# A change to a kernel

A Trainium2 kernel in raw Bass. Each change is traced through the code before it is run; then its result is given, and at the end why.

## The inputs

The reference program's inputs, by name, type and shape:

~~~text
x: float32 [4, 512, 512]
ctx_1024: float32 [4, 512, 256]
L0_attn_w_q: float32 [512, 512]
L0_attn_w_k: float32 [512, 512]
L0_attn_w_v: float32 [512, 512]
L0_attn_w_o: float32 [512, 512]
L0_xattn_in_proj_w: float32 [512, 256]
L0_xattn_conv_w: float32 [512, 4]
L0_xattn_conv_b: float32 [512]
L0_xattn_x_proj_w: float32 [48, 512]
L0_xattn_dt_proj_w: float32 [512, 16]
L0_xattn_dt_proj_b: float32 [512]
L0_xattn_A_log: float32 [512, 16]
L0_xattn_D: float32 [512]
L0_ffn_router_w: float32 [8, 512]
L0_ffn_w_gate: float32 [8, 352, 512]
L0_ffn_w_up: float32 [8, 352, 512]
L0_ffn_w_down: float32 [8, 512, 352]
~~~

## The kernel

This version passes the check below. Parts that the changes do not touch are left out, as marked.

~~~python
from contextlib import ExitStack
import concourse.bass as bass
from concourse import mybir
P = 128
NB, S, E = 4, 512, 512
KT = E // P
TOK = NB * S
TT = TOK // P
TB = S // P
HD, HG = 32, 4
NG = 4
NST = 16
DCX = 256
KC = DCX // P
DC = 4
# ... lines 16 to 20 left out
FK = 3
FL = FI - 2 * P
# ... lines 23 to 29 stand in the diff
KB = 1024
W_UP = 16.0
CHUNKS = 3 * NE
# ... lines 33 to 38 left out
I32 = mybir.dt.int32
# ... lines 40 to 59 left out
class Chain:
    def __init__(self, eng, sem):
        self.eng, self.sem, self.done, self.at, self.n, self.per = eng, sem, 0, 0, 0, None
    def turn(self, i, per):
        self.at, self.n, self.per = i * per + self.done, 0, per
# ... lines 65 to 67 left out
        self.at = self.done
    def mark(self, ins):
        ins.then_inc(self.sem, 1)
        self.n += 1
        if self.per is None:
            self.done, self.at, self.n = self.done + 1, self.done + 1, 0
        return self.at + self.n
    def link(self, ins):
        self.eng.wait_ge(self.sem, self.mark(ins))
def apart(eng, steps):
    eng.sem_inc(steps, 1)
def decoder_layer(nc, x, ctx_t, w_attn_t, in_w_t, ssm_par, xp_t, dt_w_t, router_t, wg_t, wu_t, wd_t,
                  k_square, k_sel, k_shift, k_head, k_route, out):
    x_tok = x.rearrange("b (t p) c -> b p t c", p=P)
    with ExitStack() as ctx:
        base = (nc.sbuf_base + 63) // 64 * 64
        def at(name, offset, shape, dt):
            return nc.alloc_sbuf_tensor_at(name, shape, dt, offset=base + int(offset))
        def psum(name, shape, dt):
            return ctx.enter_context(nc.psum_tensor(name, shape, dt))
        def sem(name):
            return ctx.enter_context(nc.semaphore(name))
        o = 0
        def take(name, shape, dt, size):
            nonlocal o
            t = at(name, o, shape, dt)
            o += size
            return t
# ... lines 96 to 124 left out
        w_stage = at("w_stage", 88 * KB, [P, 4, KT, E], F32)
        in_w = at("in_w", 126 * KB, [P, KC, E], F32)
        k_st = at("k_st", 126 * KB, [P, 2, HG, S], F16)
# ... lines 128 to 134 stand in the diff
        j_q = at("j_q", 136 * KB, [P, TB, E], BF16)
        j_qT = at("j_qT", 140 * KB, [P, KT, S], BF16)
        j_m = at("j_m", 144 * KB, [P, 2, E], F32)
        j_g = at("j_g", 144 * KB, [P, E], F32)
        xa = at("xa", 152 * KB, [P, TT, E], F32)
# ... lines 140 to 145 left out
        onesF = take("onesF", [P, P], F32, 512)
# ... lines 147 to 166 left out
        mx = take("mx", [P, TB, HG], F32, 64)
        mhl = take("mhl", [P, TB, 2 * HG], BF16, 64)
# ... lines 169 to 175 stand in the diff
        assert o <= 198 * KB + 256, o / KB
        xd = at("xd", 199 * KB, [XR, TOK], F32)
        j_n = at("j_n", 199 * KB, [P, 2, E], F32)
        j_nT = at("j_nT", 203 * KB, [P, 2, E], F32)
        c_sq = at("c_sq", 84 * KB, [P, 4, P], F32)
        c_shift = at("c_shift", 199 * KB, [P, HG, P], F32)
# ... lines 182 to 188 stand in the diff
        e_xT = at("e_xT", 140 * KB + 64, [P, 2, 2, E], F16)
        e_s = at("e_s", 144 * KB + 64, [P, 2, FI], F32)
# ... lines 191 to 197 stand in the diff
        lg = at("lg", 198 * KB + 256, [P, TT, NE], F32)
        o = ro
        pr = take("pr", [P, TT, NE], F32, 512)
        m16 = take("m16", [P, TT], F32, 64)
        z16 = take("z16", [P, TT], F32, 64)
        top8 = take("top8", [P, TT, 8], F32, 512)
        ix8 = take("ix8", [P, TT, 8], U32, 512)
        ixf = take("ixf", [P, 2, TT], F32, 128)
# ... lines 206 to 211 left out
        smat = take("smat", [P, TT, NE], F32, 512)
        sx = take("sx", [P, TT, NE], F32, 512)
# ... lines 214 to 224 stand in the diff
        c_route = at("c_route", 145 * KB, [P, TT * NE + NE * TT + TILES * NE], F32)
        cmp = at("cmp", 148 * KB, [P, TILES, NE], F32)
        of_e = at("of_e", 148 * KB, [P, TILES, NE + 1], F32)
# ... lines 228 to 230 left out
        tile_no = c_route[:, 2 * TT * NE:].rearrange("p (j e) -> p j e", e=NE)
        bank = [psum(f"bank{i}", [P, 512], F32) for i in range(8)]
        ps_misc, ps_sc, ps_o, ps_y, ps_du, ps_dA = bank[0], bank[1:3], [bank[0], bank[3]], bank[4], bank[5], bank[6:8]
# ... lines 234 to 246 stand in the diff
        f_stats, f_rstd, f_centred, f_quant, f_tr, f_trev, f_diag, f_row, f_rowev = map(
            sem, ("f_stats", "f_rstd", "f_centred", "f_quant", "f_tr", "f_trev", "f_diag", "f_row", "f_rowev"))
        f_in, f_inev, f_conv, f_silu, f_xd, f_xdev, f_tap = map(
            sem, ("f_in", "f_inev", "f_conv", "f_silu", "f_xd", "f_xdev", "f_tap"))
        d_rows = [sem("d_rows0"), sem("d_rows1")]
        d_B = [sem(f"d_B{s}") for s in range(NBB)]
        d_C = [sem(f"d_C{s}") for s in range(NCC)]
        dt_ps, dt_abs, dt_exp, dt_u1, dt_ln, dt_relu, dt_done, du_done = map(
            sem, ("dt_ps", "dt_abs", "dt_exp", "dt_u1", "dt_ln", "dt_relu", "dt_done", "du_done"))
        dA_done, dBu_pool, dBu_dve, dup_done, scan_done, hC_done, y_acc, y_ev, Du_done = map(
            sem, ("dA_done", "dBu_pool", "dBu_dve", "dup_done", "scan_done", "hC_done", "y_acc",
                  "y_ev", "Du_done"))
        q_ps, q_ev, k_ps, k_ev, v_ps, v_ev, s_ps, max_done, mhl_done, mT_ps, mT_ev = map(
            sem, ("q_ps", "q_ev", "k_ps", "k_ev", "v_ps", "v_ev", "s_ps", "max_done", "mhl_done",
                  "mT_ps", "mT_ev"))
        q_hi, q_lo, k_hi, k_lo, d_q, d_k = map(sem, ("q_hi", "q_lo", "k_hi", "k_lo", "d_q", "d_k"))
        d_parts, sp_steps = sem("d_parts"), sem("sp_steps")
        st_ps, exp_done, pv_done, o_ev, dtw_ev = map(sem, ("st_ps", "exp_done", "pv_done", "o_ev", "dtw_ev"))
        main_done = sem("main_done")
        d_jx, j_used, j_quant, j_tr, j_trev, j_proj, j_x1, j_stats, j_rstd, j_silu, j_zt, j_gate = map(
            sem, ("d_jx", "j_used", "j_quant", "j_tr", "j_trev", "j_proj", "j_x1", "j_stats", "j_rstd",
# ... lines 268 to 276 stand in the diff
        hi_done, w_split, e_hi, a_hi = map(sem, ("hi_done", "w_split", "e_hi", "a_hi"))
        e_tr, e_trev, e_g, e_silu, e_act, e_at, e_atev, e_d, e_dev = map(
            sem, ("e_tr", "e_trev", "e_g", "e_silu", "e_act", "e_at", "e_atev", "e_d", "e_dev"))
        vf_ones = sem("vf_ones")
        r_at, r_empty = sem("r_at"), sem("r_empty")
        id_done, y_home = sem("id_done"), sem("y_home")
        d_out = [sem(f"d_out{i}") for i in range(4)]
# ... lines 284 to 295 left out
        def _(sp):
            def load_w(w):
                sp.dma_start(w_stage[:, w], w_attn_t[w].rearrange("(k p) o -> p k o", p=P)).then_inc(d_w[w], 16)
            def load_x(b):
                sp.dma_start(xa[:, b * TB:(b + 1) * TB], x_tok[b]).then_inc(d_x[b], 16)
# ... lines 301 to 312 left out
            for w in range(1, 4):
                load_w(w)
# ... lines 315 to 323 stand in the diff
                sp.dma_start(Cs[n % NCC][:], bc_rows[b, NST + n:NST + n + 1].broadcast_to([P, S])).then_inc(d_C[n % NCC], 16)
            for b in range(NB):
# ... lines 326 to 337 left out
            def parts_out(to, staged):
                sp.dma_start(to, staged[:]).then_inc(d_parts, 16)
# ... lines 340 to 346 stand in the diff
            parts_out(k_parts, parts_b)
            sp.wait_ge(d_parts, 32)
# ... lines 349 to 380 left out
            with sp.Fori(0, TURNS - 1) as it:
                load_turn(it, False)
            load_turn(TURNS - 1, True)
            sp.wait_ge(main_done, 4)
            def load_wd(experts):
# ... lines 386 to 391 stand in the diff
                w, w_t, done = ((wg, wg_t, d_wg), (wu, wu_t, d_wu))[b // 2]
# ... lines 393 to 424 stand in the diff
            pool.sem_inc(hC_done, NCC)
            pool.sem_inc(dBu_pool, NPL)
# ... lines 427 to 432 left out
            def softplus_end(nx, par_, i, part):
# ... lines 434 to 441 left out
                elif part == 3:
                    pool.wait_ge(dt_ln, i)
                    own.link(nc.gpsimd.tensor_tensor(delta[:, par_], delta[:, par_], sp_ab[:], ALU.add))
                    pool.sem_inc(dt_done, 1)
# ... lines 446 to 483 left out
            pool.sem_inc(main_done, 1)
# ... lines 485 to 487 left out
            def rstd_2(b):
                pool.wait_ge(j_stats2, b + 1)
                nc.gpsimd.tensor_tensor(rs2[:, bass.ts(b, TB)], vare[:], halfs[:], ALU.pow).then_inc(j_rstd2, 1)
            rstd_1(0)
            with pool.Fori(0, NB - 1) as b:
# ... lines 493 to 509 stand in the diff
                        pool.wait_ge(d_ey[half], 16 * j)
                    if j and half:
                        pool.sem_inc(y_home, 1)
                    pool.indirect_dma_start(out=out_h, out_offset=bass.IndirectOffsetOnAxis(ap=ids[:, half, j:j + 1], axis=0),
# ... lines 514 to 522 stand in the diff
            own = Chain(act, act_own)
            for free, count in ((exp_done, 1), (y_ev, 1), (f_trev, 2), (f_rowev, 1), (f_inev, 2),
                                (f_xdev, 1), (f_silu, 2), (j_trev, 2), (j_ntev, 2)):
                act.sem_inc(free, count)
            def magnitudes(w):
                act.wait_ge(d_w[w], 16)
                own.link(nc.scalar.activation(f_junk[:], w_stage[:, w], ACT.Abs, accum_out=wstat[:, 0, w:w + 1]))
                act.sem_inc(wabs_done, 1)
            magnitudes(0)
            def take_in(b, g):
                act.wait_ge(f_in, b * NG + g + 1)
                nc.scalar.activation(f_xp[:, g, DC - 1:], bank[3 + g % 2][:], ACT.Copy).then_inc(f_inev, 1)
            def first_tap(b, g):
                act.wait_ge(f_inev, b * NG + g + 3)
                act.wait_ge(f_silu, b * NG + g + 1)
                nc.scalar.activation(f_cv[:, g % 2], f_xp[:, g, 0:S], ACT.Identity, bias=par[:, g, DC:DC + 1],
                                     scale=par[:, g, 0:1]).then_inc(f_tap, 1)
# ... lines 540 to 542 left out
            def take_xd(b):
                act.wait_ge(f_xd, b + 1)
                nc.scalar.activation(xd[:, bass.ts(b, S)], bank[5][0:XR, :], ACT.Copy).then_inc(f_xdev, 1)
            def front(b, before):
# ... lines 547 to 551 left out
                for t in range(TB):
                    nc.scalar.activation(f_xc[:, t], xa[:, b * TB + t], ACT.Identity,
                                         bias=nmean[:, t:t + 1]).then_inc(f_centred, 1)
# ... lines 555 to 566 left out
                for t in range(TB):
                    act.wait_ge(f_tr, b * TB + t + 1)
                    nc.scalar.activation(xqT[:, :, bass.ds(b * S + t * P, P)],
                                         bank[t % 2].bitcast(BF16)[:, 0:E].rearrange("p (k c) -> p k c", k=KT),
                                         ACT.Copy).then_inc(f_trev, 1)
# ... lines 572 to 574 left out
                nc.scalar.activation(scale_row[:, bass.ts(b, S)], bank[2][:], ACT.Copy).then_inc(f_rowev, 1)
# ... lines 576 to 581 left out
            def softplus_mid(g, i, to, part):
                if part == 0:
                    act.wait_ge(dt_ps, i)
                    nc.scalar.activation(du[:, to], ps_misc[:], ACT.Relu, bias=par[:, g, dtb:dtb + 1]).then_inc(dt_relu, 1)
                    nc.scalar.activation(sp_ab[:], ps_misc[:], ACT.Abs, bias=par[:, g, dtb:dtb + 1]).then_inc(dt_abs, 1)
                elif part == 1:
                    act.wait_ge(dt_abs, i)
                    nc.scalar.activation(sp_ex[:], sp_ab[:], ACT.Exp, scale=-1.0).then_inc(dt_exp, 1)
                elif part == 2:
                    act.wait_ge(dt_exp, i)
                    nc.scalar.activation(sp_u1[:], sp_ex[:], ACT.Copy, bias=1.0).then_inc(dt_u1, 1)
# ... lines 593 to 597 left out
            own.link(nc.scalar.activation(negA[:], par[:, :, DC + 3:], ACT.Exp))
            own.link(nc.scalar.activation(negA[:], negA[:], ACT.Copy, scale=-1.0))
# ... lines 600 to 606 stand in the diff
            act.wait_ge(k_ev, 1)
            nc.scalar.activation(parts_b[:, 0], pT[:, 1], ACT.Copy).then_inc(k_hi, 1)
            nc.scalar.activation(dt_wc[:], dt_w[:, P:2 * P], ACT.Copy).then_inc(dtw_ev, 1)
            act.wait_ge(dt_done, 1)
            for n in range(2):
                nc.scalar.activation(ps_dA[n][:], delta[:, 0], ACT.Exp, scale=negA[:, 0, n:n + 1]).then_inc(dA_done, 1)
            act.wait_ge(du_done, 1)
            act.wait_ge(f_xdev, NB + 1)
            nc.scalar.activation(ps_du[:], du[:, 0], ACT.Copy).then_inc(dup_done, 1)
            def y_home(it):
                act.wait_ge(y_acc, it * NST + NST + NHC)
                apart(act, act_steps)
                nc.scalar.activation(uy[:, it], ps_y[:], ACT.Copy).then_inc(y_ev, 1)
            def turn(it, first):
                b, g = it // NG, it % NG
                for n in range(NST):
# ... lines 623 to 627 left out
                    nc.scalar.activation(ps_dA[(n + 2) % NDA][:], delta[:, nx % 2], ACT.Exp,
                                         scale=negA[:, nx % NG, (n + 2) % NST:(n + 2) % NST + 1]).then_inc(dA_done, 1)
                    if n == DT_STEP:
                        act.wait_ge(pv_done, it * 16 + NPT)
                        apart(act, act_steps)
                        nc.scalar.activation(pT[:, 2], uy[:, it], ACT.Identity,
                                             scale=par[:, g, DC + 2:DC + 3]).then_inc(Du_done, 1)
# ... lines 635 to 638 left out
                    if n == NST - 2:
# ... lines 640 to 642 left out
                        nc.scalar.activation(ps_du[:], du[:, (it + 1) % 2], ACT.Copy).then_inc(dup_done, 1)
                    if n == Q_STEP + 1:
# ... lines 645 to 647 left out
                        nc.scalar.activation(parts[:, 0], pT[:, 0], ACT.Copy).then_inc(q_hi, 1)
# ... lines 649 to 652 left out
                    if n == MT_STEP:
# ... lines 654 to 657 left out
                        for t in range(TB):
                            ins = nc.scalar.activation(vf[:, t, :, 0:HD],
# ... lines 660 to 687 left out
            def gate(b, t):
                nc.scalar.activation(j_z[:, t], xa[:, b * TB + t], ACT.Silu, bias=nmean[:, t:t + 1],
                                     scale=rstd[:, t:t + 1]).then_inc(j_silu, 1)
            def norm(b):
                act.wait_ge(j_nm2, b * 2 + 2)
                def norm_back(t):
                    act.wait_ge(j_nt, b * TB + t + 3)
                    nc.scalar.activation(j_nT[:, t % 2], bank[5 + t % 2][:], ACT.Copy).then_inc(j_ntev, 1)
                for t in range(TB):
                    act.wait_ge(j_nt, b * TB + t + 1)
                    nc.scalar.activation(j_n[:, t % 2], xa[:, b * TB + t], ACT.Identity,
                                         bias=nm2[:, bass.ds(b * TB + t, 1)],
                                         scale=rs2[:, bass.ds(b * TB + t, 1)]).then_inc(j_norm, 1)
# ... lines 701 to 705 left out
            with act.Fori(0, NB - 1) as b:
                act.wait_ge(j_nm2, b * 2 + 1)
# ... lines 708 to 713 left out
            def high_part(c):
                e = c % NE
                if c == 0:
                    act.wait_ge(d_wg, 16 * NE)
                elif c == NE:
                    act.wait_ge(d_wu, 16 * NE)
                if c >= 2:
                    act.wait_ge(w_split, c if c == 2 * NE else c - 1)
                if c < 2 * NE:
                    w, w16 = ((wg, wg16), (wu, wu16))[c // NE]
                    nc.scalar.activation(w16[:, e, 0], w[:, e], ACT.Copy, scale=W_UP).then_inc(hi_done, 1)
                else:
                    act.wait_ge(d_wd[e > 1], 64 if e < 2 else 32 * (NE - 2))
                    nc.scalar.activation(wd16[:, e, 0, 0:FK - 1], wd[:, e, 0:FK - 1], ACT.Copy, scale=W_UP)
                    nc.scalar.activation(wd16[0:FL, e, 0, FK - 1], wd[0:FL, e, FK - 1], ACT.Copy, scale=W_UP).then_inc(hi_done, 1)
            act.wait_ge(j_nm2, NB * 2 - 1)
# ... lines 730 to 732 left out
            high_part(0)
            high_part(1)
            norm(NB - 1)
            high_part(2)
# ... lines 737 to 751 stand in the diff
                nc.scalar.activation(e_xT[:, c, 0], bank[0][:], ACT.Copy).then_inc(e_hi, 1)
            def act_high(j, c):
                act.wait_ge(e_at, j + 3)
                act.wait_ge(e_d, j + 1)
                nc.scalar.activation(e_aT[:, c, 0].rearrange("p f c -> p (f c)"), bank[5][:, 0:FK * P], ACT.Copy).then_inc(a_hi, 1)
            def silu(j, c):
# ... lines 758 to 772 stand in the diff
            act_high(LAST - 1, 1)
            silu(LAST, 0)
            act_high(LAST, 0)
        @block.tensor
        def _(pe):
            mm = nc.tensor.matmul
            for free, count in ((y_acc, NHC), (pv_done, NPT), (j_zt, 1), (j_nt, 2), (e_tr, 2),
                                (e_g, 2), (e_at, 2), (e_d, 2)):
                pe.sem_inc(free, count)
            pe.wait_ge(consts, 3)
            pe.wait_ge(wabs_done, 1)
            mm(bank[6][:, 0:1], onesF[:], wstat[:, 0, 0:1], start=True, stop=True).then_inc(wsum_done, 1)
# ... lines 785 to 998 left out
            pe.wait_ge(r_mask, 1)
            mm(bank[0][:, 0:TT * NE], triB[:], ohB[:].rearrange("p t e -> p (t e)"), start=True, stop=True)
            mm(bank[1][:, 0:TT * NE], onesB[:], ohB[:].rearrange("p t e -> p (t e)"),
               start=True, stop=True).then_inc(r_rank, 1)
            pe.wait_ge(r_at, 1)
# ... lines 1004 to 1013 stand in the diff
                last.then_inc(e_tr, 1)
# ... lines 1015 to 1042 left out
            pe.wait_ge(w_split, CHUNKS)
            gate_up(0, 0, expert(0))
            pe.wait_ge(w_split, CHUNKS + 1)
# ... lines 1046 to 1061 left out
        def _(dve):
            own = Chain(dve, dve_own)
            v = nc.vector
            for free, count in ((scan_done, NDB), (dBu_dve, NDV), (o_ev, 2), (j_x1, 2), (j_gate, 1), (j_used, 1),
                                (j_lgev, 1), (e_trev, 1), (e_act, 2), (e_atev, 1), (e_dev, 2)):
                dve.sem_inc(free, count)
            own.link(v.memset(f_xp[:, :, 0:DC - 1], 0.0))
# ... lines 1069 to 1076 stand in the diff
            v.tensor_copy(maskK[:], c_sq[:, 2])
            v.tensor_copy(triB[:], c_sq[:, 3])
            v.tensor_copy(shift[:], c_shift[:]).then_inc(consts, 1)
            def ternary(ws, sums, w_0):
                r = slice(w_0, w_0 + ws)
                own.link(v.tensor_scalar(wstat[:, 1, r], sums, 1.0 / (E * E), 1e-5, ALU.mult, ALU.max))
                own.link(v.reciprocal(wstat[:, 2, r], wstat[:, 1, r]))
                for w in range(w_0, w_0 + ws):
                    own.link(v.tensor_scalar(w_stage[:, w], w_stage[:, w], wstat[:, 2, w:w + 1], 1.0, ALU.mult, ALU.min))
                    own.link(v.tensor_scalar(w_stage[:, w], w_stage[:, w], -1.0, ROUND, ALU.max, ALU.add))
                    v.tensor_scalar(wT[:, w], w_stage[:, w], ROUND, None, ALU.subtract).then_inc(wt_done, 1)
            def stats_x(b):
                for t in range(TB):
                    own.mark(v.bn_stats(bn6[:, t], xa[:, b * TB + t]))
                dve.wait_ge(dve_own, own.at + own.n)
# ... lines 1092 to 1094 left out
                dve.wait_ge(dve_own, own.at + own.n)
                own.mark(v.tensor_scalar(nmean[:], mv[:, :, 0], -1.0, None, ALU.mult))
                v.tensor_scalar(vare[:], mv[:, :, 1], EPS, None, ALU.add).then_inc(f_stats, 1)
            def quantise_x(b):
# ... lines 1099 to 1106 left out
                for t in range(TB):
                    own.link(v.tensor_scalar(f_xm[:, t], f_xc[:, t], qs[:, t:t + 1], ROUND, ALU.mult, ALU.add))
                    v.tensor_scalar(f_xq[:, t], f_xm[:, t], ROUND, 127.0, ALU.subtract, ALU.min).then_inc(f_quant, 1)
# ... lines 1110 to 1112 left out
            def convolve(b, g):
                dve.wait_ge(f_tap, b * NG + g + 1)
                for j in range(1, DC):
                    ins = v.scalar_tensor_tensor(out=f_cv[:, g % 2], in0=f_xp[:, g, j:j + S], scalar=par[:, g, j:j + 1],
# ... lines 1117 to 1302 left out
            dve.wait_ge(d_route, 16)
            own.link(v.tensor_reduce(m16[:], lg[:], AX, ALU.max))
            v.tensor_tensor(pr[:], lg[:], over_e(m16), ALU.subtract).then_inc(r_c, 1)
            dve.wait_ge(r_exp, 1)
# ... lines 1307 to 1311 left out
            dve.wait_ge(dve_own, own.at)
            for t in range(TT):
                own.mark(v.max_index(ix8[:, t], top8[:, t], pr[:, t]))
            dve.wait_ge(dve_own, own.at)
            own.link(v.tensor_tensor(z16[:], top8[:, :, 0], top8[:, :, 1], ALU.add))
            own.link(v.tensor_scalar(z16[:], z16[:], 1e-20, None, ALU.add))
            own.link(v.reciprocal(m16[:], z16[:]))
            for j in range(2):
                own.mark(v.tensor_tensor(meta[:, :, WEIGHT - E + j], top8[:, :, j], m16[:], ALU.mult))
# ... lines 1321 to 1326 stand in the diff
                                          cnt[:].rearrange("p e t -> p (e t)"), 0.0, ALU.mult, ALU.add))
            own.mark(v.tensor_tensor(cnt[:], incl[:], cnt[:], ALU.subtract))
            own.mark(v.memset(ones8[:], 1.0))
            own.link(v.tensor_scalar(nt[:, 0], incl[:, :, TT - 1], 1.0 / P, 127.0 / 256, ALU.mult, ALU.add))
            own.link(v.tensor_scalar(nt[:, 1], nt[:, 0], ROUND, None, ALU.add))
            own.link(v.tensor_scalar(nt[:, 0], nt[:, 1], ROUND, None, ALU.subtract))
            own.link(v.tensor_tensor_scan(nt[:, 2], ones8[:], nt[:, 0], 0.0, ALU.mult, ALU.add))
            own.link(v.tensor_tensor(nt[:, 3], nt[:, 2], nt[:, 0], ALU.subtract))
            own.link(v.tensor_scalar(nt[:, 3], nt[:, 3], float(P), None, ALU.mult))
            own.link(v.tensor_tensor(smat[:], bank[0][:, 0:TT * NE].rearrange("p (t e) -> p t e", e=NE),
                                     cnt[:].rearrange("p e t -> p t e"), ALU.add))
            own.link(v.tensor_tensor(smat[:], smat[:], nt[:, 3:4].broadcast_to([P, TT, NE]), ALU.add))
# ... lines 1339 to 1361 stand in the diff
            v.tensor_tensor(at_slot[:], iota_p[:, None, :].broadcast_to([P, NE, P]),
                            pos[:, 0, :, None].broadcast_to([P, NE, P]), ALU.is_equal).then_inc(r_at, 1)
            split_weights(2)
            own.mark(v.tensor_tensor(of_e[:], tef[:, :, None].broadcast_to([P, TILES, NE + 1]),
                                     iota_p[:, None, 0:NE + 1].broadcast_to([P, TILES, NE + 1]), ALU.is_equal))
            own.mark(v.tensor_copy(empty_e[:, NE:NE + 1], pad_p[:]))
            dve.wait_ge(r_empty, 1)
# ... lines 1369 to 1375 stand in the diff
            v.memset(e_a[:, :, FI:], 0.0).then_inc(w_split, 1)
# ... lines 1377 to 1398 stand in the diff
                v.scalar_tensor_tensor(out=e_a[:, c, 0:FI], in0=bank[3 + c][:, 0:FI], scalar=1 / W_UP, in1=e_s[:, c],
                                       op0=ALU.mult, op1=ALU.mult).then_inc(e_act, 1)
            def act_low(j, c):
                dve.wait_ge(a_hi, j + 1)
                v.tensor_tensor(e_aT[:, c, 1].rearrange("p f c -> p (f c)"), bank[5][:, 0:FK * P],
                                e_aT[:, c, 0].rearrange("p f c -> p (f c)"), ALU.subtract).then_inc(e_atev, 1)
            def rows_out(j, c, half):
# ... lines 1406 to 1431 stand in the diff
                rows_out(j - 1, (j - 1) % 2, (j - 1) // 2)
            act_low(LAST, 0)
            rows_out(LAST, 0, LAST // 2)
# ... lines 1435 to 1477 left out
~~~

## The check

Each version is built for the chip and then run in the instruction-level simulator with its race detector on. The run must end, and the outputs must be finite and agree with the reference within bounds. A version can fail by a data race, a semaphore race, a deadlock, NaN or inf, wrong values, a read of memory that it has not written, or a refusal by the build. The simulator fills memory that was never written with NaN and refuses most reads of bytes that still belong to an earlier tile.

## Change 1, to the kernel above

~~~diff
--- before.py
+++ after.py
@@ -23,7 +23,7 @@
 TILES = (2 * TOK) // P + NE - 1
 LAST = TILES - 1
 EW = E + 6
-TOKEN, EMPTY, SECOND, WEIGHT = E, E + 2, E + 3, E + 4
+MEAN, DEV, EXPERT, WEIGHT = E, E + 1, E + 2, E + 4
 EH = E // 2
 EPS = 1e-5
 ROUND = 1.5 * 2.0**23
@@ -128,7 +128,6 @@
         xp_w = at("xp_w", 130 * KB, [P, NG, XR], F32)
         dt_w = at("dt_w", 134 * KB, [XR, E], F32)
         parts = at("parts", 86 * KB, [P, 2, S], F16)
-        zeros = at("zeros", 131.75 * KB, [P, EW], F32)
         j_z = at("j_z", 120 * KB, [P, TB, E], F32)
         j_x = at("j_x", 128 * KB, [P, TB, E], F32)
         wT = at("wT", 136 * KB, [P, 4, KT, E], BF16)
@@ -169,7 +168,6 @@
         rden = take("rden", [P, HG, TB], F32, 64)
         nm2 = take("nm2", [P, TT], F32, 64)
         rs2 = take("rs2", [P, TT], F32, 64)
-        slot = take("slot", [P, 2, TT], I32, 128)
         tile_e = take("tile_e", [P, TILES], I32, 192)
         pad_p = take("pad_p", [P, 1], F32, 32)
         rw = take("rw", [P, KT, NE], F32, 128)
@@ -182,7 +180,15 @@
         wg = at("wg", 8.25 * KB, [P, NE, KT, FI], F32)
         wu = at("wu", 52.25 * KB, [P, NE, KT, FI], F32)
         wd = at("wd", 97 * KB, [P, NE, FK, E], F32)
-        e_x = at("e_x", 136 * KB, [P, 2, EW], F32)
+        e_x = at("e_x", 168 * KB, [P, 2, EW], F32)
+        is_slot = at("is_slot", 152 * KB, [P, 2, TT, P], BF16)
+        is_tile = at("is_tile", 160 * KB, [P, 2, TT, 2, TILES], BF16)
+        tok = at("tok", 165 * KB, [P, 2, TILES], F32)
+        gid = at("gid", 165 * KB + 512, [P, TILES], I32)
+        tile_1 = at("tile_1", 165 * KB + 768, [P, TILES], F32)
+        w_part = at("w_part", 166 * KB, [P, 2, 2], F32)
+        w_tile = at("w_tile", 166 * KB + 64, [P, TILES], F32)
+        slq = at("slq", 166 * KB + 256, [P, 3, 2, TT], F32)
         wg16 = at("wg16", 0, [P, NE, 2, KT, FI], F16)
         wu16 = at("wu16", 44 * KB, [P, NE, 2, KT, FI], F16)
         wd16 = at("wd16", 88 * KB, [P, NE, 2, FK, E], F16)
@@ -191,7 +197,6 @@
         e_a = at("e_a", 147 * KB, [P, 2, FK * P], F32)
         e_aT = at("e_aT", 199 * KB, [P, 2, 2, FK, P], F16)
         e_y = at("e_y", 202 * KB, [P, 2, E], F32)
-        j_n4 = at("j_n4", 198 * KB + 768, [P, 4, EW], F32)
         ids = at("ids", 206 * KB + 896, [P, 2, TILES], I32)
         tile_f = at("tile_f", 207 * KB + 320, [P, TILES], F32)
         ro = 186 * KB + 256
@@ -214,11 +219,10 @@
         slf = take("slf", [P, 2, TT], F32, 128)
         tef = take("tef", [P, TILES], F32, 192)
         meta = take("meta", [P, TT, EW - E], F32, 384)
-        w_tile = take("w_tile", [P, TILES], F32, 192)
-        w_part = take("w_part", [P, 2, 2], F32, 32)
         iota_p = take("iota_p", [P, P], F32, 512)
         pos = take("pos", [P, 3, NE], F32, 96)
         pad_b = take("pad_b", [P, 1], BF16, 32)
+        pad_1 = take("pad_1", [P, 1], F32, 32)
         empty_e = take("empty_e", [P, NE + 1], F32, 64)
         empty_t = take("empty_t", [P, TILES], F32, 192)
         assert o <= 194 * KB + 256, o / KB
@@ -234,13 +238,13 @@
         ps_k, ps_v, ps_max = bank[1], bank[3], bank[1:3]
         ps_z = bank[4:7]
         bc_rows = nc.dram_tensor("bc_rows", (NB, NBC, S), F32, kind="Internal").ap()
-        slots_x = nc.dram_tensor("slots_x", (TILES * P, EW), F32, kind="Internal").ap()
+        x_rows = nc.dram_tensor("x_rows", (TOK, EW), F32, kind="Internal").ap()
         q_parts, k_parts = (nc.dram_tensor(n, (P, 2, S), F16, kind="Internal").ap() for n in ("q_parts", "k_parts"))
         d_const, d_ssm, d_ctx = sem("d_const"), sem("d_ssm"), [sem("d_ctx0"), sem("d_ctx1")]
         d_w = [sem(f"d_w{i}") for i in range(4)]
         d_x = [sem(f"d_x{i}") for i in range(NB)]
-        d_zero, d_route = sem("d_zero"), sem("d_route")
-        consts, zeroed = sem("consts"), sem("zeroed")
+        d_route, d_xr = sem("d_route"), sem("d_xr")
+        consts = sem("consts")
         wabs_done, wsum_done, wt_done = sem("wabs_done"), sem("wsum_done"), sem("wt_done")
         dve_steps, act_steps, pool_steps = sem("dve_steps"), sem("act_steps"), sem("pool_steps")
         dve_own, act_own, pool_own = sem("dve_own"), sem("act_own"), sem("pool_own")
@@ -268,9 +272,10 @@
                   "j_silu", "j_zt", "j_gate"))
         j_stats2, j_rstd2, j_nm2, j_norm, j_nt, j_ntev, j_lg, j_lgev = map(
             sem, ("j_stats2", "j_rstd2", "j_nm2", "j_norm", "j_nt", "j_ntev", "j_lg", "j_lgev"))
-        r_c, r_exp, r_mask, r_rank, r_slots, r_norm = map(
-            sem, ("r_c", "r_exp", "r_mask", "r_rank", "r_slots", "r_norm"))
-        sc_done = [sem(f"sc_done{i}") for i in range(4)]
+        r_c, r_exp, r_mask, r_rank, r_slots, r_meta = map(
+            sem, ("r_c", "r_exp", "r_mask", "r_rank", "r_slots", "r_meta"))
+        r_is, r_tok, r_ids = sem("r_is"), sem("r_tok"), sem("r_ids")
+        e_nx = sem("e_nx")
         d_wg, d_wu, d_wd = sem("d_wg"), sem("d_wu"), [sem("d_wd0"), sem("d_wd1")]
         d_ex = [sem("d_ex0"), sem("d_ex1")]
         d_ey = [sem("d_ey0"), sem("d_ey1")]
@@ -315,9 +320,6 @@
             for b in range(1, NB):
                 load_x(b)
                 load_ctx(b)
-            sp.wait_ge(zeroed, 2)
-            sp.dma_start(slots_x.rearrange("(t p) c -> p t c", p=P),
-                         zeros[:, None, :].broadcast_to([P, TILES, EW])).then_inc(d_zero, 16)
             def load_B(n, b):
                 sp.dma_start(Bs[n % NBB][:], bc_rows[b, n:n + 1].broadcast_to([P, S])).then_inc(d_B[n % NBB], 16)
             def load_C(n, b):
@@ -340,7 +342,6 @@
             def stack(to, which, staged, done):
                 for r, part in enumerate(which):
                     sp.dma_start(to[r * HD:(r + 1) * HD], staged[:, part].rearrange("(h d) t -> d h t", d=HD)).then_inc(done, 16)
-            sp.wait_ge(d_zero, 16)
             sp.wait_ge(q_lo, 1)
             parts_out(q_parts, parts)
             sp.wait_ge(k_lo, 1)
@@ -386,6 +387,12 @@
                 for e in experts:
                     sp.dma_start(wd[:, e, 0:FK - 1], wd_t[e, 0:(FK - 1) * P].rearrange("(f p) o -> p f o", p=P)).then_inc(d_wd[e > 1], 16)
                     sp.dma_start(wd[0:FL, e, FK - 1], wd_t[e, (FK - 1) * P:FI]).then_inc(d_wd[e > 1], 16)
+            def rows_kept(b):
+                sp.wait_ge(j_nm2, 2 * b + 2)
+                rows = slice(b * S, (b + 1) * S)
+                sp.dma_start(x_rows[rows].rearrange("(t p) c -> p t c", p=P)[:, :, 0:E],
+                             xa[:, b * TB:(b + 1) * TB]).then_inc(d_xr, 16)
+                sp.dma_start(out[rows].rearrange("(t p) c -> p t c", p=P), xa[:, b * TB:(b + 1) * TB]).then_inc(d_out[b], 16)
             for b in range(NB):
                 sp.wait_ge(j_used, b + 1)
                 sp.dma_start(j_x[:], x_tok[b]).then_inc(d_jx, 16)
@@ -393,32 +400,19 @@
                 half = slice(b % 2 * NE // 2, (b % 2 + 1) * NE // 2)
                 for e in range(half.start, half.stop):
                     sp.dma_start(w[:, e], w_t[e].rearrange("(k p) i -> p k i", p=P)).then_inc(done, 16)
-            sp.wait_ge(j_nm2, 2 * (NB - 1))
+                if b:
+                    rows_kept(b - 1)
             load_wd([0, 1])
-            sp.wait_ge(j_nm2, 2 * NB)
+            rows_kept(NB - 1)
             sp.dma_start(c_route[:], k_route).then_inc(d_route, 16)
             load_wd(range(2, NE))
-            for b in range(NB):
-                sp.dma_start(out[b * S:(b + 1) * S].rearrange("(t p) c -> p t c", p=P),
-                             xa[:, b * TB:(b + 1) * TB]).then_inc(d_out[b], 16)
-            sp.wait_ge(w_split, CHUNKS)
-            for c in range(4):
-                sp.wait_ge(sc_done[c], 8 * TT)
-            slots_xt = slots_x.rearrange("(t p) c -> t p c", p=P)
-            with sp.Fori(0, TILES // 2) as i:
-                for c in range(2):
-                    sp.wait_ge(e_tr, i * 2 + c + 1)
-                    sp.wait_ge(id_done, i * 2 + c + 1)
-                    sp.dma_start(e_x[:, c], slots_xt[i * 2 + c]).then_inc(d_ex[c], 16)
-            sp.wait_ge(e_tr, LAST + 1)
-            sp.wait_ge(id_done, LAST + 1)
-            sp.dma_start(e_x[:, 0], slots_xt[LAST]).then_inc(d_ex[0], 16)
+            sp.wait_ge(r_meta, 1)
+            sp.dma_start(x_rows.rearrange("(t p) c -> p t c", p=P)[:, :, E:EW], meta[:]).then_inc(d_xr, 16)
             for c in range(2):
                 sp.wait_ge(d_ey[c], 16 * TILES)
         @block.gpsimd
         def _(pool):
             own = Chain(pool, pool_own)
-            nc.gpsimd.memset(zeros[:, 0:E], 0.0).then_inc(zeroed, 1)
             nc.gpsimd.memset(onesF[:], 1.0).then_inc(consts, 1)
             nc.gpsimd.memset(onesB[:], 1.0).then_inc(consts, 1)
             own.link(nc.gpsimd.memset(halfs[:], -0.5))
@@ -493,17 +487,17 @@
                 rstd_2(b)
                 rstd_1(b + 1)
             rstd_2(NB - 1)
-            pool.wait_ge(r_slots, 1)
-            pool.wait_ge(d_zero, 16)
-            for t in range(TT):
-                pool.wait_ge(r_norm, t + 1)
-                for j in range(2):
-                    pool.indirect_dma_start(
-                        out=slots_x, out_offset=bass.IndirectOffsetOnAxis(ap=slot[:, j, t:t + 1], axis=0),
-                        in_=j_n4[:, t % 4], in_offset=None).then_inc(sc_done[t % 4], 16)
+            for b in range(NB):
+                pool.wait_ge(d_out[b], 16)
+            pool.wait_ge(d_xr, 16 * NB)
+            def rows_in(j):
+                if j >= 2:
+                    pool.wait_ge(e_tr, j + 1)
+                    pool.wait_ge(id_done, j - 1)
+                pool.indirect_dma_start(out=e_x[:, j % 2], out_offset=None, in_=x_rows,
+                                        in_offset=bass.IndirectOffsetOnAxis(ap=gid[:, j:j + 1], axis=0)).then_inc(d_ex[j % 2], 16)
             out_h = out.rearrange("t (h c) -> (t h) c", h=2)
             def rows_home(j):
-                pool.wait_ge(id_done, j + 3)
                 pool.wait_ge(e_dev, j + 3)
                 for half in range(2):
                     if j:
@@ -514,9 +508,13 @@
                                             in_=e_y[:, j % 2, half * EH:(half + 1) * EH], in_offset=None,
                                             compute_op=ALU.add).then_inc(d_ey[half], 16)
             pool.sem_inc(y_home, 2)
-            for b in range(NB):
-                pool.wait_ge(d_out[b], 16)
+            pool.wait_ge(r_ids, 1)
+            pool.wait_ge(d_xr, 16 * NB + 16)
+            for j in range(4):
+                rows_in(j)
             for j in range(TILES):
+                if 4 <= j + 4 < TILES:
+                    rows_in(j + 4)
                 rows_home(j)
         @block.scalar
         def _(act):
@@ -600,7 +598,6 @@
             for part in range(4):
                 softplus_mid(0, 1, 0, part)
             take_xd(NB - 1)
-            act.wait_ge(d_zero, 16)
             act.wait_ge(vf_ones, 1)
             act.wait_ge(q_ev, 1)
             nc.scalar.activation(parts[:, 0], pT[:, 0], ACT.Copy).then_inc(q_hi, 1)
@@ -737,15 +734,12 @@
             high_part(3)
             act.wait_ge(r_c, 1)
             nc.scalar.activation(pr[:], pr[:], ACT.Exp).then_inc(r_exp, 1)
-            act.wait_ge(r_slots, 1)
-            for t in range(TT):
-                if t >= 4:
-                    act.wait_ge(sc_done[t % 4], 32 * (t // 4))
-                nc.scalar.activation(j_n4[:, t % 4, E:EW], meta[:, t], ACT.Copy)
-                nc.scalar.activation(j_n4[:, t % 4, 0:E], xa[:, t], ACT.Identity, bias=nm2[:, t:t + 1],
-                                     scale=rs2[:, t:t + 1]).then_inc(r_norm, 1)
-                for c in ([4 + t + t // 4, 5 + t + t // 4] if t % 4 == 3 else [4 + t + t // 4]):
-                    high_part(c)
+            for c in range(4, CHUNKS):
+                high_part(c)
+            def normed(j, c, half):
+                act.wait_ge(d_ex[c], half * 16 + 16)
+                nc.scalar.activation(e_x[:, c, 0:E], e_x[:, c, 0:E], ACT.Identity, bias=e_x[:, c, MEAN:MEAN + 1],
+                                     scale=e_x[:, c, DEV:DEV + 1]).then_inc(e_nx, 1)
             def transposed(j, c):
                 act.wait_ge(e_tr, j + 3)
                 act.wait_ge(e_g, j + 1)
@@ -758,15 +752,20 @@
                 act.wait_ge(e_g, j + 3)
                 act.wait_ge(e_act, j + 1)
                 nc.scalar.activation(e_s[:, c], bank[1 + c][:, 0:FI], ACT.Silu, scale=1 / W_UP).then_inc(e_silu, 1)
+            normed(0, 0, 0)
+            normed(1, 1, 0)
+            act.wait_ge(w_split, CHUNKS + 1)
             transposed(0, 0)
             transposed(1, 1)
             silu(0, 0)
+            normed(2, 0, 1)
             with act.Fori(0, TILES // 2 - 1) as i:
                 for c in range(2):
                     j = i * 2 + c + 1
                     transposed(j + 1, c)
                     act_high(j - 1, c)
                     silu(j, 1 - c)
+                    normed(j + 2, 1 - c, i + 1 + c)
             transposed(LAST, 0)
             act_high(LAST - 2, 0)
             silu(LAST - 1, 1)
@@ -1004,10 +1003,16 @@
             for e in range(NE):
                 last = mm(bank[7][:, e:e + 1], at_slot[:, e], pad_b[:], start=True, stop=True)
             last.then_inc(r_empty, 1)
+            pe.wait_ge(r_is, 1)
+            for j in range(2):
+                for t in range(TT):
+                    last = mm(bank[2][:, 0:2 * TILES], is_slot[:, j, t], is_tile[:, j, t].rearrange("p a q -> p (a q)"),
+                              start=j == 0 and t == 0, stop=j == 1 and t == TT - 1)
+            last.then_inc(r_tok, 1)
             def expert(j):
                 return pe.value_load(tile_e[0:1, bass.ds(j, 1)], min_val=0, max_val=NE - 1)
             def rows_t(j, c, half):
-                pe.wait_ge(d_ex[c], half * 16 + 16)
+                pe.wait_ge(e_nx, j + 1)
                 pe.wait_ge(e_trev, j + 1)
                 for k in range(KT):
                     last = nc.tensor.transpose(bank[0][:, k * P:(k + 1) * P], e_x[:, c, k * P:(k + 1) * P], identF[:])
@@ -1069,8 +1074,6 @@
             dve.wait_ge(d_const, 48)
             own.link(v.tensor_reduce(clip[:, 0:1], c_sq[:, 3], AX, ALU.add))
             own.link(v.tensor_scalar(pad_p[:], clip[:, 0:1], -1.0, P - 1.0, ALU.mult, ALU.add))
-            own.link(v.memset(zeros[:, E:EW], 0.0))
-            v.memset(zeros[:, TOKEN + 1:EMPTY + 1], 1.0).then_inc(zeroed, 1)
             v.tensor_copy(identF[:], c_sq[:, 0])
             v.tensor_copy(identB[:], c_sq[:, 0])
             v.tensor_copy(maskQ[:], c_sq[:, 1])
@@ -1321,6 +1324,12 @@
                 own.link(v.tensor_copy(ixf[:, j], ix8[:, :, j]))
                 own.link(v.tensor_tensor(oh[:, j], iota_e, over_e(ixf[:, j]), ALU.is_equal))
             v.tensor_tensor(ohB[:], oh[:, 0], oh[:, 1], ALU.add).then_inc(r_mask, 1)
+            own.mark(v.tensor_copy(meta[:, :, MEAN - E], nm2[:]))
+            own.mark(v.tensor_copy(meta[:, :, DEV - E], rs2[:]))
+            for j in range(2):
+                own.mark(v.tensor_scalar(meta[:, :, EXPERT - E + j], ixf[:, j], 1.0, None, ALU.add))
+            own.link(v.tensor_tensor_scan(iota_p[:], onesF[:], onesF[:], -1.0, ALU.mult, ALU.add))
+            dve.sem_inc(r_meta, 1)
             dve.wait_ge(r_rank, 1)
             own.link(v.tensor_copy(cnt[:], bank[1][:, 0:TT * NE].rearrange("p (t e) -> p e t", e=NE)))
             own.link(v.tensor_tensor_scan(incl[:].rearrange("p e t -> p (e t)"), c_route[:, TT * NE:2 * TT * NE],
@@ -1339,23 +1348,38 @@
             for j in range(2):
                 own.link(v.tensor_tensor(sx[:], smat[:], oh[:, j], ALU.mult))
                 own.link(v.tensor_reduce(slf[:, j], sx[:], AX, ALU.add))
-            own.mark(v.tensor_copy(slot[:], slf[:]))
+            sq, sm, su = slq[:, 0], slq[:, 1], slq[:, 2]
+            for b in range(NB):
+                dve.wait_ge(d_out[b], 16)
+            dve.wait_ge(d_xr, 16 * NB)
+            own.link(v.tensor_scalar(su, slf[:], 1.0 / P, -127.0 / 256, ALU.mult, ALU.add))
+            own.link(v.tensor_scalar(sm, su, ROUND, None, ALU.add))
+            own.link(v.tensor_scalar(sq, sm, ROUND, None, ALU.subtract))
+            own.link(v.scalar_tensor_tensor(out=sm, in0=sq, scalar=-float(P), in1=slf[:], op0=ALU.mult, op1=ALU.add))
+            for j in range(2):
+                own.mark(v.tensor_tensor(is_tile[:, j, :, 0], slq[:, 0, j, :, None].broadcast_to([P, TT, TILES]),
+                                         iota_p[:, None, 0:TILES].broadcast_to([P, TT, TILES]), ALU.is_equal))
+            for j in range(2):
+                own.mark(v.tensor_tensor(is_slot[:, j], iota_p[:, None, :].broadcast_to([P, TT, P]),
+                                         slq[:, 1, j, :, None].broadcast_to([P, TT, P]), ALU.is_equal))
+            own.link(v.tensor_scalar(pad_1[:], pad_p[:], 1.0, None, ALU.add))
+            for j in range(2):
+                own.mark(v.tensor_tensor(is_tile[:, j, :, 1], is_tile[:, j, :, 0],
+                                         iota_p[:, 0:TT, None].broadcast_to([P, TT, TILES]), ALU.mult))
+            dve.wait_ge(dve_own, own.at)
+            for j in range(2):
+                own.mark(v.tensor_scalar(is_tile[:, j, :, 0], is_tile[:, j, :, 0], pad_1[:, 0:1], None, ALU.mult))
+            dve.wait_ge(dve_own, own.at)
+            dve.sem_inc(r_is, 1)
             own.link(v.tensor_tensor(cmp[:], tile_no, nt[:, 2:3].broadcast_to([P, TILES, NE]), ALU.is_ge))
             own.link(v.tensor_reduce(tef[:], cmp[:], AX, ALU.add))
             own.link(v.tensor_scalar(tile_f[:], tef[:], float(NE - 1), None, ALU.min))
-            own.mark(v.tensor_copy(meta[:, :, SECOND - E], ixf[:, 1]))
-            own.mark(v.memset(meta[:, :, EMPTY - E], 0.0))
-            own.link(v.tensor_scalar(z16[:], tile_no[:, 0:TT, 0], float(P), pad_p[:, 0:1], ALU.mult, ALU.add))
-            for half in range(2):
-                own.mark(v.tensor_scalar(meta[:, :, half], z16[:], 2.0, float(half), ALU.mult, ALU.add))
-            dve.wait_ge(dve_own, own.at)
             v.tensor_copy(tile_e[:], tile_f[:]).then_inc(r_slots, 1)
             per_e = incl[:, :, TT - 1]
             own.mark(v.scalar_tensor_tensor(out=pos[:, 0], in0=ohB[:, 0], scalar=-4.0 * P, in1=bank[0][:, 0:NE],
                                             op0=ALU.mult, op1=ALU.add))
             own.mark(v.scalar_tensor_tensor(out=pos[:, 1], in0=nt[:, 0], scalar=-float(P), in1=per_e, op0=ALU.mult, op1=ALU.add))
-            own.link(v.tensor_tensor_scan(iota_p[:], onesF[:], onesF[:], -1.0, ALU.mult, ALU.add))
-            own.mark(v.tensor_copy(pad_b[:], pad_p[:]))
+            own.link(v.tensor_copy(pad_b[:], pad_p[:]))
             own.link(v.scalar_tensor_tensor(out=pos[:, 2], in0=per_e, scalar=float(P), in1=pos[:, 0], op0=ALU.is_lt, op1=ALU.mult))
             own.link(v.tensor_tensor(pos[:, 1], pos[:, 1], pos[:, 2], ALU.subtract))
             own.link(v.tensor_scalar(pos[:, 0], pos[:, 1], pad_p[:, 0:1], float(P), ALU.add, ALU.add))
@@ -1369,7 +1393,19 @@
             own.link(v.tensor_copy(empty_e[:, 0:NE], bank[7][:, 0:NE]))
             own.link(v.tensor_tensor(of_e[:], of_e[:], empty_e[:, None, :].broadcast_to([P, TILES, NE + 1]), ALU.mult))
             own.link(v.tensor_reduce(empty_t[:], of_e[:], AX, ALU.add))
-            own.link(v.tensor_scalar(empty_t[:], empty_t[:], 2.0, None, ALU.mult))
+            dve.wait_ge(r_tok, 1)
+            own.mark(v.tensor_copy(tok[:], bank[2][:, 0:2 * TILES].rearrange("p (a q) -> p a q", a=2)))
+            own.mark(v.tensor_scalar(tile_1[:], tile_f[:], 1.0, None, ALU.add))
+            own.link(v.tensor_scalar(empty_t[:], empty_t[:], 1.0, None, ALU.add))
+            own.mark(v.scalar_tensor_tensor(out=tile_1[:], in0=tok[:, 0], scalar=0.0, in1=tile_1[:], op0=ALU.not_equal, op1=ALU.mult))
+            own.mark(v.scalar_tensor_tensor(out=empty_t[:], in0=tok[:, 0], scalar=0.0, in1=empty_t[:], op0=ALU.is_equal, op1=ALU.mult))
+            own.link(v.scalar_tensor_tensor(out=tok[:, 1], in0=tok[:, 1], scalar=float(P), in1=tok[:, 0], op0=ALU.mult, op1=ALU.add))
+            own.link(v.scalar_tensor_tensor(out=tok[:, 0], in0=tok[:, 1], scalar=-1.0, in1=empty_t[:], op0=ALU.add, op1=ALU.add))
+            own.mark(v.tensor_copy(gid[:], tok[:, 0]))
+            for half in range(2):
+                own.mark(v.tensor_scalar(ids[:, half], tok[:, 0], 2.0, float(half), ALU.mult, ALU.add))
+            dve.wait_ge(dve_own, own.at)
+            dve.sem_inc(r_ids, 1)
             split_weights(3)
             for c in range(4, CHUNKS):
                 split_weights(c)
@@ -1377,22 +1413,17 @@
             def low_part(j, c):
                 dve.wait_ge(e_hi, j + 1)
                 v.tensor_tensor(e_xT[:, c, 1], bank[0][:], e_xT[:, c, 0], ALU.subtract).then_inc(e_trev, 1)
-            def row_ids(j, c):
-                second, e = e_x[:, c, SECOND:SECOND + 1], tile_f[:, bass.ds(j, 1)]
+            def weigh(j, c):
+                e = tile_1[:, bass.ds(j, 1)]
                 apart(dve, dve_steps)
-                own.mark(v.scalar_tensor_tensor(out=w_part[:, c, 0:1], in0=second, scalar=e, in1=e_x[:, c, WEIGHT:WEIGHT + 1],
-                                                op0=ALU.not_equal, op1=ALU.mult))
-                own.mark(v.scalar_tensor_tensor(out=w_part[:, c, 1:2], in0=second, scalar=e, in1=e_x[:, c, WEIGHT + 1:EW],
-                                                op0=ALU.is_equal, op1=ALU.mult))
+                for k in range(2):
+                    ins = v.scalar_tensor_tensor(out=w_part[:, c, k:k + 1], in0=e_x[:, c, EXPERT + k:EXPERT + k + 1], scalar=e,
+                                                 in1=e_x[:, c, WEIGHT + k:WEIGHT + k + 1], op0=ALU.is_equal, op1=ALU.mult)
+                    own.mark(ins)
                 dve.wait_ge(dve_own, own.at + own.n)
+                dve.sem_inc(id_done, 1)
                 apart(dve, dve_steps)
                 own.mark(v.tensor_tensor(w_tile[:, bass.ds(j, 1)], w_part[:, c, 0:1], w_part[:, c, 1:2], ALU.add))
-                apart(dve, dve_steps)
-                for half in range(2):
-                    ins = v.scalar_tensor_tensor(out=ids[:, half, bass.ds(j, 1)], in0=e_x[:, c, EMPTY:EMPTY + 1],
-                                                 scalar=empty_t[:, bass.ds(j, 1)],
-                                                 in1=e_x[:, c, TOKEN + half:TOKEN + half + 1], op0=ALU.mult, op1=ALU.add)
-                ins.then_inc(id_done, 1)
             def act(j, c):
                 dve.wait_ge(e_silu, j + 1)
                 dve.wait_ge(e_at, j + 1)
@@ -1406,26 +1437,23 @@
                 dve.wait_ge(e_d, j + 3)
                 dve.wait_ge(y_home, j + 1)
                 v.tensor_scalar(e_y[:, c], bank[6 + c][:], 1 / W_UP, w_tile[:, bass.ds(j, 1)], ALU.mult, ALU.mult).then_inc(e_dev, 1)
-            for c in range(4):
-                dve.wait_ge(sc_done[c], 8 * TT)
-            dve.sem_inc(id_done, 2)
             low_part(0, 0)
-            row_ids(0, 0)
+            weigh(0, 0)
             low_part(1, 1)
-            row_ids(1, 1)
+            weigh(1, 1)
             act(0, 0)
             with dve.Fori(0, TILES // 2 - 1) as i:
                 own.turn(i, 6)
                 for c in range(2):
                     j = i * 2 + c + 1
                     low_part(j + 1, c)
-                    row_ids(j + 1, c)
+                    weigh(j + 1, c)
                     act_low(j - 1, c)
                     act(j, 1 - c)
                     rows_out(j - 1, c, i)
             own.ended(TILES // 2 - 1)
             low_part(LAST, 0)
-            row_ids(LAST, 0)
+            weigh(LAST, 0)
             for j in (LAST - 1, LAST):
                 act_low(j - 1, (j - 1) % 2)
                 act(j, j % 2)
~~~

### Trace

1. The diff, in order:
- Column names: MEAN, DEV, EXPERT, EXPERT+1, WEIGHT, WEIGHT+1 fill columns E to E+5.
- `zeros` and `slot` go, with their memsets and the `d_zero` and `zeroed` waits.
- `e_x` moves to 168 KB. `is_slot`, `is_tile`, `tok`, `gid`, `tile_1`, `w_part`, `w_tile`, `slq` lie at 152 to 167 KB, inside `xa`. `j_n4` goes, `pad_1` comes.
- DRAM `slots_x` becomes `x_rows`. New semaphores are `d_xr`, `r_meta`, `r_is`, `r_tok`, `r_ids`, `e_nx`.
- SP: `rows_kept(b)` copies `xa` to `x_rows` and `out`, and a meta DMA follows `r_meta`.
- Pool: the scatter becomes a gather `rows_in` into `e_x`.
- ACT: `normed` works in place on `e_x`, with a wait for `w_split` CHUNKS+1.
- PE: 32 matmuls go to bank 2, and `rows_t` waits on `e_nx`.
- DVE: inversion of the slots, `gid`, `ids`, and `weigh` in place of `row_ids`.

2. Sizes. The old chunk list runs 4 to 23, so CHUNKS=24, NE=8, TILES=39, LAST=38. `is_slot` has 2·16·128·2 = 8192 B (152 to 160 KB). `is_tile` has 2·16·2·39·2 = 4992 B, ending before 165 KB. `tok` is 312 B under 512, `gid` 156 B under 256, `tile_1` ends before 166 KB, `w_tile` ends at 166 KB+220, and `slq` takes 384 B from +256. `e_x` is 4144 B from 168 KB. The new tiles do not overlap each other. They all replace parts of `xa` (152 to 184 KB).

3. Are all columns of `x_rows` written? `rows_kept` writes 0:E for four batches. `meta` gives nm2, rs2, two experts plus one, and two weights: six columns. `r_meta` follows an `own.link` that waits for every earlier mark. All are written before the gather's `d_xr` of 80.

4. Is the inversion right? For slot 128q+r, `su` = q + r/128 − 127/256, which rounds to q for r=0 and r=127. Then `sm` = r. With start only at j=0,t=0, bank 2 receives p+1 and t for the one match, exact in bf16 (at most 128). `tok` becomes 128t+p+1. An empty row gives −1+empty_t+1. `tile_1` is 0 for empties while the stored experts are at least 1, so their weight is 0. Values hold.

5. Bank 2: DVE copies `tok` after `r_tok`. The first `gate_up` waits for `w_split` CHUNKS, incremented by DVE after that copy. Closed. The increments run `r_is`, then `r_at`, `r_empty`, `r_tok`, and PE needs nothing from DVE that follows its own increment. There is no cycle.

6. `iota_p` moves earlier. The marks of `pos[:, 0]` and `pos[:, 1]` are now covered by the link of `pad_b`, before they are read. Closed by that line.

7. Ring of `e_x`. `rows_in(2)` waits `e_tr` 3 (two free plus tile 0) and `id_done` 1. `normed` in the loop: i=0, c=0 takes tile 3 with half 1, `d_ex[1]` 32; c=1 takes tile 4 with half 2, `d_ex[0]` 48; at i=17, c=1 takes tile 38 with half 19, 320. A middle trip i=9, c=0 takes tile 21 with half 10, 176. Each previous gather on that semaphore was awaited before the next issue. `weigh` marks 3, twice a trip, matching `own.turn(i, 6)`.

8. Does `rows_in(j + 4)` before `rows_home(j)` stall? `rows_in(4)` needs tile 2 transposed and weighed, and that happens before `rows_out(0)` in the loop. `rows_out(2)` needs `y_home` 3, from `rows_home(1)`, which follows `rows_in(5)` and tile 3; tile 3 is transposed one trip step earlier. No stall.

9. `transposed(0, 0)` writes `e_xT` at 140 KB, over the last expert of `wd`. The new `act.wait_ge(w_split, CHUNKS + 1)` stands before it. Closed. `rows_kept(b - 1)` waits for `j_nm2` 2b after the load of `j_x` b. Pool's `rstd_2(b)` precedes `rstd_1(b + 1)`, so that count needs no later load.

10. Is the overwriting of `xa` ordered after the DMAs that read it? For the `out` copies each batch has its own `d_out[b]`, with 16 as the total. For the `x_rows` copies DVE has one line, `dve.wait_ge(d_xr, 16 * NB)`, a wait for 64. The increments of `d_xr` are four row DMAs (64) and the meta DMA (16), 80 in all. So 64 is not the final value.

11. Can the meta DMA be in flight before the four row copies have landed? SP issues it after only `sp.wait_ge(r_meta, 1)`. SP itself has no wait on `d_xr`. DVE does `dve.sem_inc(r_meta, 1)` before its own waits on `d_out` and `d_xr`. Nothing on the path to `r_meta` waits for `d_xr`: `d_route` belongs to the later `c_route` load. Could being issued later on the same queue close it? The Trainium skill's page on DMA says completion is not FIFO per issuing engine, and that two DMAs in flight on one semaphore let a later one's early increments fill an earlier one's count. Example: rows 0 to 2 give 48, rows 3 stands at 8 and meta at 8, and the sum is 64. The question stays open in the machine: the wait can be met by different sets of increments.

12. Consequence: DVE then writes `slq`, `is_slot` and `is_tile` over `xa` while a row DMA may still read batch 0 or 1. Do the `d_out` waits stand in for it? They count other DMAs, issued after each row copy. Pool's `pool.wait_ge(d_xr, 16 * NB)` has the same ambiguity, though Pool's later wait for 80 is the total and makes the gather sound. In places the kernel keeps a wait below the total apart by separate semaphores, as with `d_wd[e > 1]`, `d_x[b]` and `d_out[b]`.

13. Weighing. The arithmetic, the space, the rings and the waits for progress hold. The fault is the wait for 64 on `d_xr` with the fifth DMA unordered against it. It is present on every schedule as an ambiguity of the semaphore. The data race on `xa` derives from it. The forecast is a report of a semaphore race on `d_xr`, with the data race on `xa` as second candidate.

Verdict before the run: it fails with a semaphore race (chance of passing: 10 in 100).

### Result

The version passed the check.

## Why change 1 passed

A near version failed with a data race:

~~~text
RaceCondition: Single-core race (core 0)
WRITE(e_xT_149) without proper synchronization with prior op READ(wd_136) which is DVE instruction #1379, but this WRITE is only synchronized with DVE instructions through #1376.
Prior Instruction I-6730 : DVE TensorScalarPtr wait:S[w_split]>=23 out=[dt.float16@wd16_148_set+23040:[[24576, 128], [1, 1024]]] in=[dt.float32@wd_136_set+10752:[[12288, 128], [1, 1024]], 16, dt.float16@wd16_148_set+21504:[[24576, 128], [1, 1024]]] op0=AluOpType.mult reverse0=False op1=AluOpType.subtract reverse1=False apply_transpose=False is_tensor_scalar_addr=False is_scalar_tensor_tensor=True is_tensor_tensor_scan=False negate_second_output=False 
[cut]
~~~

From that version to this one:

~~~diff
--- before.py
+++ after.py
@@ -755,4 +755,5 @@
             normed(0, 0, 0)
             normed(1, 1, 0)
+            act.wait_ge(w_split, CHUNKS + 1)
             transposed(0, 0)
             transposed(1, 1)
~~~

The easiest break is the first write of `e_xT`. It lies at 140 KB + 64 for 4096 bytes. `wd` runs from 97 to 145 KB, with expert 7 starting at 139 KB. In the passing kernel SP held every `e_x` load behind `sp.wait_ge(w_split, CHUNKS)`. `transposed` could therefore not follow before the weights were split. The change removes that wait and gathers rows from Pool.

Without a replacement, ACT's last weight wait is in `high_part(23)`, which waits for `w_split` 22. The near version's message fits: the READ of `wd_136_set+10752`, which is 7 × 1536, belongs to expert 7's low part. It is DVE #1379, while ACT is ordered only through #1376. The one differing line, `act.wait_ge(w_split, CHUNKS + 1)`, covers all 24 splits and the `e_a` memset.

The `d_xr` wait also has an order. DVE passes `dve.wait_ge(d_route, 16)` before it increments `r_meta`, and SP issues `c_route` after the fourth row copy. The rule is from the Trainium skill's DMA page: descriptors are consumed in ring order, and a semaphore increment lands only after that engine's earlier writes. `c_route` spans 128 partitions, so all 16 engines take part. That the checker accepts it for this reason is likely; a chip was not run.

The trace in hindsight. The forecast was wrong. Step 11 went wrong: "Nothing on the path to `r_meta` waits for `d_xr`: `d_route` belongs to the later `c_route` load." Being later on the same SP queue is what makes it useful. The step cited the warning that completion is not FIFO, but not the strongly ordered increment beside it, nor how many engines `c_route` uses. The page's counterexample is a later DMA on one engine.

The printed `rows_kept(NB - 1)`, the `c_route` load after it, and `dve.wait_ge(d_route, 16)` before `m16` show that 64 is reached before the meta DMA is issued. The case of 48 + 8 + 8 cannot arise under that rule. Step 12's race on `xa` and the ambiguity claimed in steps 12 and 13, Pool's wait for 64 included, fall with it, while the counts of step 10 are right: the `x_rows` copies of batches 0 to 3 have landed by then.

Step 9 visited the real risk and closed it correctly, though without naming the removed SP wait or the count of 22 that ACT otherwise has.

To carry over. When a change puts a partial count and a later DMA on one semaphore, check whether the later DMA's issue already depends on an intervening DMA of the same queue that uses all 16 engines. When a load moves to another queue, find which writes its removed waits had protected.
